# A change to a kernel

A Trainium2 kernel in Tile for eight cores. Each change is traced through the code before it is run; then its result is given, and at the end why.

## The inputs

From the reference program:

~~~python
kernel_name = 'mk_recurrent_d2_jaxref_r8_69b37c'
~~~

The reference program's inputs, by name, type and shape, before any split over the cores:

~~~text
L0_attn_x: bfloat16 [8, 512, 128]
L0_attn_Wq: bfloat16 [128, 128]
L0_attn_bq: bfloat16 [128]
L0_attn_Wk: bfloat16 [128, 128]
L0_attn_bk: bfloat16 [128]
L0_attn_Wv: bfloat16 [128, 128]
L0_attn_bv: bfloat16 [128]
L0_ffn_gate: bfloat16 [128, 8]
L0_ffn_W1: bfloat16 [8, 128, 256]
L0_ffn_b1: bfloat16 [8, 256]
L0_ffn_W2: bfloat16 [8, 256, 128]
L0_ffn_b2: bfloat16 [8, 128]
L1_attn_norm_w: bfloat16 [128]
L1_attn_in_proj_w: bfloat16 [512, 128]
L1_attn_conv_w: bfloat16 [256, 4]
L1_attn_conv_b: bfloat16 [256]
L1_attn_x_proj_w: bfloat16 [40, 256]
L1_attn_dt_proj_w: bfloat16 [256, 8]
L1_attn_dt_proj_b: bfloat16 [256]
L1_attn_A_log: bfloat16 [256, 16]
L1_attn_D: bfloat16 [256]
L1_attn_out_proj_w: bfloat16 [128, 256]
L1_ffn_centroids: bfloat16 [8, 128]
L1_ffn_gamma: bfloat16 [8, 128]
L1_ffn_beta: bfloat16 [8, 128]
L1_ffn_W1: bfloat16 [8, 512, 128]
L1_ffn_b1: bfloat16 [8, 512]
L1_ffn_W2: bfloat16 [8, 128, 512]
L1_ffn_b2: bfloat16 [8, 128]
~~~

## The kernel

This version passes the check below.

~~~python
import concourse.bass as bass
from concourse import mybir
from concourse.masks import make_identity
from contextlib import ExitStack
F32 = mybir.dt.float32
BF = mybir.dt.bfloat16
HF = mybir.dt.float16
AF = mybir.ActivationFunctionType
OP = mybir.AluOpType
AX = mybir.AxisListType
EPS = 1e-5
NEG = -1.0e30
T, D, TB = 512, 128, 4
E0, H0 = 8, 256
E1, F1 = 8, 512
DI, NS = 256, 16
def input_shard_spec():
    return {"L0_attn_x": (("core_a", "core_b", "hbm"), None, None)}
def kernel(tc, ins, outs):
    nc = tc.nc
    V, S, G, PE, SP = nc.vector, nc.scalar, nc.gpsimd, nc.tensor, nc.sync
    out = outs[0]
    with ExitStack() as ctx:
        cst = ctx.enter_context(tc.tile_pool(name="cst", bufs=1))
        wk = ctx.enter_context(tc.tile_pool(name="wk", bufs=1))
        rot = ctx.enter_context(tc.tile_pool(name="rot", bufs=4))
        pp = ctx.enter_context(tc.tile_pool(name="pp", bufs=1, space=bass.MemoryType.PSUM))
        flip, solo = [0], [False]
        def ps(name, tag=None, shape=(128, 512), dt=F32):
            if tag is None:
                flip[0] += 1
                tag = "pa" if solo[0] or flip[0] % 2 else "pb"
            bufs = {"pa": 3, "pb": 3, "acc": 2}[tag]
            return pp.tile(list(shape), dt, name=name, tag=tag, bufs=bufs)
        def sb(shape, dt, name, tag=None):
            return wk.tile(shape, dt, name=name, tag=tag or name)
        def con(shape, dt, name):
            return cst.tile(shape, dt, name=name)
        def mm(o, a, b, start=True, stop=True):
            PE.matmul(o, lhsT=a, rhs=b, start=start, stop=stop, skip_group_check=True)
        ctx.enter_context(tc.manual_schedule())
        S.preload_act_table_set("exp_and_others")
        wrm = con([128, T], BF, "wrm")
        V.memset(wrm[:], 0.0)
        def zpad(n, name, eng=V):
            t = con([128, n], BF, name)
            eng.memset(t[:], 0.0)
            return t
        vecs = zpad(128, "vecs")
        b20 = zpad(128, "b20")
        bvr = zpad(128, "bvr")
        idb = con([128, 128], BF, "idb")
        make_identity(nc, idb[:])
        cgb = zpad(128, "cgb")
        xpn = zpad(DI, "xpn")
        cbr = zpad(DI, "cbr")
        b11 = zpad(F1, "b11")
        b21 = zpad(128, "b21")
        nhalf = con([128, 4], F32, "nhalf")
        V.memset(nhalf[:], -0.5)
        xb = sb([128, TB, D], BF, "xb")
        gateb, wq, wkk, wv = con([128, E0], BF, "gateb"), con([128, 128], BF, "wq"), con([128, 128], BF, "wkk"), con([128, 128], BF, "wv")
        bqc = con([128, 1], BF, "bqc")
        w10 = con([128, E0, H0], BF, "w10")
        w20 = con([128, E0, 2, 128], BF, "w20")
        winp = con([128, 4, 128], BF, "winp")
        cwb = con([128, 2, 4], BF, "cwb")
        wout = con([128, DI], BF, "wout")
        dtp = con([128, 2, 8], BF, "dtp")
        alog = con([128, 2, NS], BF, "alog")
        w11t = con([128, 1, E1 * F1], BF, "w11t")
        w21t = con([128, 4, E1 * 128], BF, "w21t")
        SP.dma_start(out=xb[:].rearrange("p (h q) d -> p h (q d)", h=2), in_=ins["L0_attn_x"][0, :, :].rearrange("(h p q) d -> p h (q d)", h=2, q=2))
        S.dma_start(out=gateb[:], in_=ins["L0_ffn_gate"][:, :])
        SP.dma_start(out=wkk[:], in_=ins["L0_attn_Wk"][:, :])
        S.dma_start(out=wq[:], in_=ins["L0_attn_Wq"][:, :])
        S.dma_start(out=bqc[:], in_=ins["L0_attn_bq"][:].rearrange("(h o) -> h o", o=1))
        S.dma_start(out=wv[:], in_=ins["L0_attn_Wv"][:, :])
        G.dma_start(out=vecs[0:16, :], in_=ins["L0_ffn_b1"][:, :].rearrange("e (j h) -> (e j) h", h=128))
        G.dma_start(out=vecs[16:17, :], in_=ins["L1_attn_norm_w"][:].rearrange("(o h) -> o h", o=1))
        G.dma_start(out=vecs[17:19, :], in_=ins["L1_attn_dt_proj_b"][:].rearrange("(o h) -> o h", o=2))
        G.dma_start(out=vecs[19:21, :], in_=ins["L1_attn_D"][:].rearrange("(o h) -> o h", o=2))
        for q in range(2):
            SP.dma_start(out=w10[:, q * 4:q * 4 + 4, :], in_=ins["L0_ffn_W1"][q * 4:q * 4 + 4, :, :].rearrange("e d h -> d e h"))
        ones = con([128, T], BF, "ones")
        V.memset(ones[:], 1.0)
        SP.dma_start(out=bvr[0:1, :], in_=ins["L0_attn_bv"][:].rearrange("(o h) -> o h", o=1))
        SP.dma_start(out=cwb[:], in_=ins["L1_attn_conv_w"][:, :].rearrange("(i e) k -> e i k", e=128))
        SP.dma_start(out=cgb[0:8, :], in_=ins["L1_ffn_centroids"][:, :])
        SP.dma_start(out=cgb[8:16, :], in_=ins["L1_ffn_gamma"][:, :])
        SP.dma_start(out=cgb[16:24, :], in_=ins["L1_ffn_beta"][:, :])
        SP.dma_start(out=xpn[0:40, :], in_=ins["L1_attn_x_proj_w"][:, :])
        SP.dma_start(out=winp[:], in_=ins["L1_attn_in_proj_w"][:, :].rearrange("(i e) d -> e i d", e=128))
        SP.dma_start(out=dtp[:], in_=ins["L1_attn_dt_proj_w"][:, :].rearrange("(i e) k -> e i k", e=128))
        SP.dma_start(out=b20[0:8, :], in_=ins["L0_ffn_b2"][:, :])
        for q in range(2):
            SP.dma_start(out=w20[:, q * 4:q * 4 + 4, :, :], in_=ins["L0_ffn_W2"][q * 4:q * 4 + 4, :, :].rearrange("e (j h) d -> h e j d", h=128))
        SP.dma_start(out=wout[:], in_=ins["L1_attn_out_proj_w"][:, :])
        SP.dma_start(out=alog[:], in_=ins["L1_attn_A_log"][:, :].rearrange("(i e) k -> e i k", e=128))
        SP.dma_start(out=cbr[0:1, :], in_=ins["L1_attn_conv_b"][:].rearrange("(o h) -> o h", o=1))
        SP.dma_start(out=b11[0:8, :], in_=ins["L1_ffn_b1"][:, :])
        SP.dma_start(out=b21[0:8, :], in_=ins["L1_ffn_b2"][:, :])
        SP.dma_start_transpose(out=w11t[:], in_=ins["L1_ffn_W1"][:, :, :].rearrange("e f d -> (e f) d"))
        SP.dma_start_transpose(out=w21t[:], in_=ins["L1_ffn_W2"][:, :, :].rearrange("e d f -> (e d) f"))
        idh = con([128, 128], HF, "idh")
        G.tensor_copy(idh[:], idb[:])
        def warm(n, N=512):
            p = ps("pwarm", "acc")
            for _ in range(n):
                mm(p[:, 0:N], wrm[:, 0:128], wrm[:, 0:N])
        warm(5)
        def stats(dst, src, nm, tbs):
            st = sb([128, len(tbs), 6], F32, nm + "st%d" % tbs[0])
            for k, t in enumerate(tbs):
                V.bn_stats(st[:, k, :], src[:, t, :])
            for k, t in enumerate(tbs):
                V.bn_aggr(dst[:, t, :], st[:, k, :])
        mv0 = sb([128, TB, 2], F32, "mv0")
        stats(mv0, xb, "l0", range(TB))
        r0 = sb([128, TB], F32, "r0")
        ve0 = sb([128, TB], F32, "ve0")
        V.tensor_scalar(ve0[:], mv0[:, :, 1], EPS, None, op0=OP.add)
        G.tensor_tensor(r0[:], ve0[:], nhalf[:], op=OP.pow)
        negi = con([128, 128], BF, "negi")
        G.tensor_scalar(negi[:], idb[:], NEG, 1.0, op0=OP.mult, op1=OP.mult)
        id2 = con([128, 128, 2], HF, "id2")
        G.tensor_copy(id2[:], idb[:].unsqueeze(2).to_broadcast([128, 128, 2]))
        pxr = ps("pxr")
        for t in range(TB):
            mm(pxr[:, t * 128:(t + 1) * 128], xb[:, t, :], idb[:])
        warm(3, 256)
        xtr = sb([128, T], BF, "xtr")
        S.copy(xtr[:], pxr[:])
        xn = sb([128, TB, D], HF, "xn")
        for t in range(TB):
            V.tensor_scalar(xn[:, t, :], xb[:, t, :], mv0[:, t, 0:1], r0[:, t:t + 1], op0=OP.subtract, op1=OP.mult)
        plg = ps("plg")
        for t in range(TB):
            mm(plg[:, t * 8:t * 8 + 8], xtr[:, t * 128:(t + 1) * 128], gateb[:])
        mm(plg[:, 32:40], ones[:, 0:128], gateb[:])
        pm = ps("pm")
        mm(pm[:, 0:128], wq[:], wkk[:])
        mm(pm[:, 128:129], wkk[:], bqc[:])
        mqk = con([128, 128], HF, "mqk")
        S.mul(mqk[:], pm[:, 0:128], 1.0 / 128)
        ccol = con([128, 1], F32, "ccol")
        S.mul(ccol[:], pm[:, 128:129], 1.0 / 128)
        warm(4, 256)
        pxt = ps("pxt")
        for t in range(TB):
            mm(pxt[:, t * 128:(t + 1) * 128], xn[:, t, :], idh[:])
        xnt = sb([128, T], HF, "xnt")
        S.copy(xnt[:, 0:256], pxt[:, 0:256])
        V.tensor_copy(xnt[:, 256:512], pxt[:, 256:512])
        pm2 = ps("pm2")
        mm(pm2[:, 256:384], wv[:], idb[:])
        mm(pm2[:, 384:512], vecs[:], idb[:])
        vcol = con([128, 24], F32, "vcol")
        V.tensor_copy(vcol[:], pm2[:, 384:408])
        wvt = con([128, 128], HF, "wvt")
        S.copy(wvt[:], pm2[:, 256:384])
        def b3(a):
            return a.unsqueeze(2).to_broadcast([128, TB, 8])
        def gating():
            lg = sb([128, TB, 8], F32, "lg")
            V.tensor_tensor(lg[:], plg[:, 32:40].unsqueeze(1).to_broadcast([128, TB, 8]), b3(mv0[:, :, 0]), op=OP.mult)
            V.tensor_tensor(lg[:], plg[:, 0:32].rearrange("p (t e) -> p t e", e=8), lg[:], op=OP.subtract)
            m1 = sb([128, TB], F32, "m1")
            V.tensor_reduce(m1[:], lg[:], axis=AX.X, op=OP.max)
            dl = sb([128, TB, 8], F32, "dl")
            V.tensor_tensor(dl[:], lg[:], b3(m1[:]), op=OP.subtract)
            V.tensor_tensor(dl[:], dl[:], b3(r0[:]), op=OP.mult)
            ex0 = sb([128, TB, 8], F32, "ex0")
            S.activation(ex0[:], dl[:], AF.Exp)
            eq = sb([128, TB, 8], F32, "eq")
            V.tensor_scalar(eq[:], dl[:], 0.0, NEG, op0=OP.is_ge, op1=OP.mult)
            V.tensor_tensor(eq[:], eq[:], dl[:], op=OP.add)
            m2 = sb([128, TB], F32, "m2")
            V.tensor_reduce(m2[:], eq[:], axis=AX.X, op=OP.max)
            mk = sb([128, TB, 8], F32, "mk")
            V.tensor_tensor(mk[:], dl[:], b3(m2[:]), op=OP.is_ge)
            yield
            V.tensor_tensor(mk[:], mk[:], ex0[:], op=OP.mult)
            ssum = sb([128, TB], F32, "ssum")
            V.tensor_reduce(ssum[:], mk[:], axis=AX.X, op=OP.add)
            zsum = sb([128, TB], F32, "zsum")
            V.tensor_reduce(zsum[:], ex0[:], axis=AX.X, op=OP.add)
            V.scalar_tensor_tensor(ssum[:], zsum[:], 1e-12, ssum[:], op0=OP.mult, op1=OP.max)
            V.reciprocal(ssum[:], ssum[:])
            V.tensor_tensor(wgt[:], mk[:], b3(ssum[:]), op=OP.mult)
            V.tensor_copy(wgp[:, :, 0:8], wgt[:])
            yield
        wgt = sb([128, TB, 8], F32, "wgt")
        wgp = sb([128, TB, 128], HF, "wgp")
        G.memset(wgp[:], 0.0)
        ohp = sb([128, TB, 128], HF, "ohp")
        amp = sb([128, TB, 128], HF, "amp")
        G.memset(ohp[:], 0.0)
        G.memset(amp[:], 0.0)
        cdg = con([128, 2, 4, 128], BF, "cdg")
        cw32 = con([128, 2, 4], F32, "cw32")
        G.tensor_copy(cw32[:], cwb[:])
        for i in range(2):
            for k in range(4):
                G.tensor_scalar(cdg[:, i, k, :], idb[:], cw32[:, i, k:k + 1], 1.0, op0=OP.mult, op1=OP.mult)
        ddg = con([128, 2, 128], HF, "ddg")
        for i in range(2):
            G.tensor_scalar(ddg[:, i, :], idb[:], vcol[:, 19 + i:20 + i], 0.5, op0=OP.mult, op1=OP.mult)
        cvw = con([128, 2, 4, 128], HF, "cvw")
        zw, wot = con([128, 2, 128], HF, "zw"), con([128, 2, 128], HF, "wot")
        xpt = con([128, 2, 128], HF, "xpt")
        dtpt = con([128, DI], BF, "dtpt")
        cgt = con([128, 24], F32, "cgt")
        centh = con([128, 8], BF, "centh")
        wdt = con([128, 2, DI], HF, "wdt")
        dtpp = con([128, 2, 128], BF, "dtpp")
        G.memset(dtpp[:], 0.0)
        G.tensor_copy(dtpp[:, :, 0:8], dtp[:])
        xpz = con([128, DI], BF, "xpz")
        G.memset(xpz[:], 0.0)
        G.tensor_copy(xpz[0:8, :], xpn[0:8, :])
        G.memset(xpt[:], 0.0)
        def prep1():
            for i in range(2):
                p = ps("pcw")
                mm(p[:], winp[:, i, :], cdg[:, i, :, :].rearrange("p k d -> p (k d)"))
                V.tensor_scalar(cvw[:, i, :, :].rearrange("p k d -> p (k d)"), p[:], vcol[:, 16:17], None, op0=OP.mult)
        def prep2():
            p = ps("pzw")
            for i in range(2):
                mm(p[:, i * 128:(i + 1) * 128], winp[:, 2 + i, :], idb[:])
                mm(p[:, 256 + i * 128:384 + i * 128], wout[:, i * 128:(i + 1) * 128], idb[:])
            S.mul(zw[:].rearrange("p i d -> p (i d)"), p[:, 0:256], vcol[:, 16:17])
            S.mul(wot[:].rearrange("p i d -> p (i d)"), p[:, 256:512], 0.5)
            p = ps("pxp")
            for i in range(2):
                mm(p[:, i * 128:(i + 1) * 128], xpn[:, i * 128:(i + 1) * 128], idb[:])
                mm(p[:, 256 + i * 128:384 + i * 128], dtpp[:, i, :], idb[:])
            S.copy(dtpt[:], p[:, 256:512])
            S.mul(xpt[:, :, 0:40], p[:, 0:256].rearrange("p (i d) -> p i d", d=128)[:, :, 0:40], 0.5)
        def prep3():
            p = ps("pwd")
            for i in range(2):
                mm(p[:, i * 256:(i + 1) * 256], xpz[:, i * 128:(i + 1) * 128], dtpt[:])
            S.mul(wdt[:].rearrange("p i d -> p (i d)"), p[:], 0.5)
        def prep0():
            p = ps("pcg")
            mm(p[:, 0:128], cgb[:], idb[:])
            V.tensor_copy(cgt[:], p[:, 0:24])
        nega = con([128, 2, NS], F32, "nega")
        a0 = sb([128, E0, 2, T], HF, "a0", "big")
        l1n = [0]
        DV = (6, 8, 9, 11, 12, 14)
        def l1(n, dve=()):
            for _ in range(n):
                k = l1n[0]
                l1n[0] += 1
                e, j = k // 2, k % 2
                p = ps("pu0")
                mm(p[:], w10[:, e, j * 128:(j + 1) * 128], xnt[:])
                bcol = vcol[:, k:k + 1]
                if k in dve:
                    V.tensor_scalar(a0[:, e, j, :], p[:], bcol, 0.0, op0=OP.add, op1=OP.max)
                else:
                    S.activation(a0[:, e, j, :], p[:], AF.Relu, bias=bcol)
        warm(3, 256)
        pg = ps("pg")
        mm(pg[:], mqk[:], xnt[:])
        gT = sb([128, T], HF, "gT")
        S.activation(gT[:], pg[:], AF.Identity, bias=ccol[:])
        gt = gating()
        next(gt)
        l1(2)
        nmx = sb([128, TB], BF, "nmx")
        for lb in range(TB):
            sl = slice(lb * 128, (lb + 1) * 128)
            p = ps("psc")
            mm(p[:], gT[:, sl], xnt[:], True, False)
            mm(p[:, sl], idb[:], negi[:], False, True)
            V.tensor_reduce(nmx[:, lb:lb + 1], p[:], axis=AX.X, op=OP.max, negate=True)
        pvv = ps("pvv")
        for t in range(TB):
            sl = slice(t * 128, (t + 1) * 128)
            mm(pvv[:, sl], xnt[:, sl], wvt[:], True, False)
            mm(pvv[:, sl], ones[:, 0:128], bvr[:], False, True)
        v1 = sb([128, TB, 129], HF, "v1")
        G.memset(v1[:, :, 128:129], 1.0)
        S.copy(v1[:, :, 0:128], pvv[:].rearrange("p (t d) -> p t d", d=128))
        prep0()
        G.tensor_copy(centh[:], cgt[:, 0:8])
        w11g = con([128, E1, F1], HF, "w11g")
        bet8 = con([128, E1, 128], BF, "bet8")
        G.memset(bet8[:], 0.0)
        for e in range(E1):
            G.tensor_copy(bet8[:, e, e:e + 1], cgt[:, 16 + e:17 + e])
        b1f = con([128, F1], HF, "b1f")
        for e in range(E1):
            G.tensor_scalar(w11g[:, e, :], w11t[:, 0, e * F1:(e + 1) * F1], cgt[:, 8 + e:9 + e], 1.0, op0=OP.mult, op1=OP.mult)
        l1(3)
        next(gt)
        pt = sb([128, TB, T], HF, "pt", "pt")
        for mb in range(TB):
            sl = slice(mb * 128, (mb + 1) * 128)
            p = ps("pst")
            mm(p[:], xnt[:, sl], gT[:], True, False)
            mm(p[:, sl], idb[:], negi[:], False, False)
            for lb in range(TB):
                mm(p[:, lb * 128:(lb + 1) * 128], nmx[:, lb:lb + 1].to_broadcast([128, 128]), idb[:], False, lb == TB - 1)
            S.activation(pt[:, mb, :], p[:], AF.Exp)
            l1(2, DV)
        l1(3, DV)
        pwt = ps("pwt")
        for t in range(TB):
            mm(pwt[:, t * 128:(t + 1) * 128], wgp[:, t, :], idh[:])
        wgT = sb([128, T], HF, "wgT")
        S.copy(wgT[:], pwt[:])
        rs = sb([128, TB], F32, "rs")
        att = sb([128, TB, D], F32, "att")
        def att_out(k):
            if True:
                pk = ps("patt")
                for q in range(2):
                    lb = 2 * k + q
                    for mb in range(TB):
                        mm(pk[:, q * 129:(q + 1) * 129], pt[:, mb, lb * 128:(lb + 1) * 128], v1[:, mb, :], mb == 0, mb == TB - 1)
                pv3 = pk[:, 0:258].rearrange("p (t d) -> p t d", d=129)
                V.reciprocal(rs[:, 2 * k:2 * k + 2], pv3[:, :, 128])
                for q in range(2):
                    lb = 2 * k + q
                    V.tensor_scalar(att[:, lb, :], pv3[:, q, 0:128], rs[:, lb:lb + 1], 0.5, op0=OP.mult, op1=OP.mult)
        pmoe = ps("pmoe", "acc")
        x1 = sb([128, TB, D], F32, "x1")
        mv1 = sb([128, TB, 2], F32, "mv1")
        va = sb([128, TB], F32, "va")
        rr = sb([128, TB], F32, "rr")
        hn = sb([128, TB, D], HF, "hn")
        hnt = sb([128, T + 4], HF, "hnt")
        G.memset(hnt[:, 0:4], 0.0)
        hnr = hnt[:, 4:T + 4].rearrange("p (h c q) -> p h q c", h=2, q=2)
        th0 = sb([128, T], F32, "th0")
        pend = []
        def acc_flush(keep=0):
            while len(pend) > keep:
                t, hf, yw = pend.pop(0)
                sl = slice(t * 128, (t + 1) * 128)
                for e4 in range(4):
                    mm(pmoe[:, sl], idh[:], yw[:, e4, :], False, hf == 1 and e4 == 3)
        def moe0_tb(t, hook=None):
            sl = slice(t * 128, (t + 1) * 128)
            mm(pmoe[:, sl], wgT[:, sl], b20[:], t == 0, False)
            for hf in range(2):
                p = ps("py0")
                for e4 in range(4):
                    e = hf * 4 + e4
                    for j in range(2):
                        mm(p[:, e4 * 128:(e4 + 1) * 128], a0[:, e, j, sl], w20[:, e, j, :], j == 0, j == 1)
                acc_flush(1)
                if hook is not None and hf == 1:
                    hook()
                yw = rot.tile([128, 4, 128], HF, name="yw")
                if hf == 0:
                    V.tensor_tensor(yw[:], p[:].rearrange("p (e d) -> p e d", d=128),
                                    wgt[:, t, hf * 4:hf * 4 + 4].unsqueeze(2).to_broadcast([128, 4, 128]), op=OP.mult)
                else:
                    for e4 in range(4):
                        S.mul(yw[:, e4, :], p[:, e4 * 128:(e4 + 1) * 128], wgt[:, t, 4 + e4:5 + e4])
                pend.append((t, hf, yw))
        ve1 = sb([128, TB], F32, "ve1")
        rho = sb([128, TB], F32, "rho")
        xn1 = sb([128, TB, D], HF, "xn1")
        def x1_half(k):
            cs = slice(k * 256, (k + 1) * 256)
            ts = slice(2 * k, 2 * k + 2)
            S.activation(th0[:, cs], pmoe[:, cs], AF.Tanh, scale=0.5)
            xv = x1[:, ts, :].rearrange("p t d -> p (t d)")
            V.scalar_tensor_tensor(xv, th0[:, cs], 1.0, pmoe[:, cs], op0=OP.add, op1=OP.mult)
            V.tensor_tensor(xv, xv, att[:, ts, :].rearrange("p t d -> p (t d)"), op=OP.mult)
            V.tensor_tensor(xv, xv, xb[:, ts, :].rearrange("p t d -> p (t d)"), op=OP.add)
            stats(mv1, x1, "l1", [2 * k, 2 * k + 1])
            V.tensor_scalar(va[:, ts], mv1[:, ts, 1], 1.0 + EPS, EPS * EPS, op0=OP.mult, op1=OP.add)
            G.tensor_tensor(rr[:, ts], va[:, ts], nhalf[:, ts], op=OP.pow)
        def rho_half(k):
            ts = slice(2 * k, 2 * k + 2)
            G.tensor_scalar(ve1[:, ts], mv1[:, ts, 1], EPS, 1.0, op0=OP.add, op1=OP.mult)
            G.tensor_tensor(rho[:, ts], ve1[:, ts], nhalf[:, ts], op=OP.pow)
            G.tensor_tensor(rho[:, ts], rho[:, ts], va[:, ts], op=OP.mult)
            G.tensor_tensor(rho[:, ts], rho[:, ts], rr[:, ts], op=OP.mult)
            for t in (2 * k, 2 * k + 1):
                G.tensor_scalar(xn1[:, t, :], hn[:, t, :], rho[:, t:t + 1], 1.0, op0=OP.mult, op1=OP.mult)
        def hn_half(k):
            for t in (2 * k, 2 * k + 1):
                V.tensor_scalar(hn[:, t, :], x1[:, t, :], mv1[:, t, 0:1], rr[:, t:t + 1], op0=OP.subtract, op1=OP.mult)
        pht = [None]
        def ht_half(k):
            pht[0] = ps("pht")
            for t in (2 * k, 2 * k + 1):
                mm(pht[0][:, t * 128:(t + 1) * 128], hn[:, t, :], idh[:])
            S.copy(hnr[:, k, :, :], pht[0][:, k * 256:(k + 1) * 256].rearrange("p (b c) -> p b c", b=2))
        K = 256
        x1f = x1[:].rearrange("p t d -> p (t d)")
        xi, pdt, pcb, pzz, zth, cls, R = {}, {}, {}, {}, {}, {}, {}
        zs = sb([128, 2, T], HF, "zs")
        dlt = sb([128, 2, T], F32, "dlt")
        du = sb([128, 2, T], HF, "du")
        dut = sb([128, TB, DI], HF, "dut")
        bt = sb([128, 8, TB, 2], HF, "bt")
        bd = sb([128, 8, TB, 128, 2], HF, "bd", "big")
        crep = sb([128, NS, T], HF, "crep")
        mrep = sb([128, E1, T], HF, "mrep")
        oht = sb([128, T], HF, "oht")
        mx = sb([128, TB], F32, "mx")
        al = sb([128, TB], F32, "al")
        am = sb([128, TB, 8], F32, "am")
        amT = sb([128, T], HF, "amT")
        c40 = con([128, 1], F32, "c40")
        G.memset(c40[:], 40.0)
        def hs(k):
            return slice(k * K, (k + 1) * K)
        def front_a(k):
            p = ps("pz")
            for i in range(2):
                mm(p[:, i * K:(i + 1) * K], zw[:, i, :], hnt[:, 4 + k * K:4 + k * K + K])
            zth[k] = sb([128, 2 * K], HF, "zth%d" % k)
            S.activation(zth[k][:], p[:], AF.Tanh, scale=0.5)
            pzz[k] = p
            xi[k] = sb([128, 2, K], HF, "xi%d" % k)
            for i in range(2):
                p = ps("pxi", "pb")
                for c in range(4):
                    mm(p[:, 0:K], cvw[:, i, c, :], hnt[:, 1 + c + k * K:1 + c + k * K + K], c == 0, False)
                mm(p[:, 0:K], cbr[:, i * 128:(i + 1) * 128], ones[:, 0:K], False, True)
                th = rot.tile([128, K], F32, name="th")
                S.activation(th[:], p[:, 0:K], AF.Tanh, scale=0.5)
                V.scalar_tensor_tensor(xi[k][:, i, :], th[:], 1.0, p[:, 0:K], op0=OP.add, op1=OP.mult)
        def zcopy(k):
            zsb = sb([128, 2 * K], HF, "zsb%d" % k)
            S.copy(zsb[:], pzz[k][:])
            o = zs[:, :, hs(k)]
            z2 = zsb[:].rearrange("p (i c) -> p i c", i=2)
            G.tensor_tensor(o, zth[k][:].rearrange("p (i c) -> p i c", i=2), z2, op=OP.mult)
            G.tensor_tensor(o, o, z2, op=OP.add)
        def front_b(k):
            p = ps("pdt", "acc")
            for i in range(2):
                for j in range(2):
                    mm(p[:, i * K:(i + 1) * K], wdt[:, j, i * 128:(i + 1) * 128], xi[k][:, j, :], j == 0, j == 1)
            pdt[k] = p
            p = ps("pcb")
            for i in range(2):
                mm(p[:, 0:K], xpt[:, i, :], xi[k][:, i, :], i == 0, i == 1)
            for b in range(2):
                for i in range(2):
                    mm(p[:, K + b * 16:K + b * 16 + 16], xi[k][:, i, b * 128:(b + 1) * 128], xpt[:, i, 8:24], i == 0, i == 1)
            pcb[k] = p
        def softplus_a(k, i):
            cl = rot.tile([128, K], F32, name="cl")
            V.tensor_scalar(cl[:], pdt[k][:, i * K:(i + 1) * K], vcol[:, 17 + i:18 + i], 40.0, op0=OP.add, op1=OP.min)
            cls[k, i] = cl
        def softplus_e(k, i):
            S.activation(cls[k, i][:], cls[k, i][:], AF.Exp)
        def softplus_l(k, i):
            S.activation(cls[k, i][:], cls[k, i][:], AF.Ln, bias=1.0)
        cdr = nc.dram_tensor("cdr", [2, NS, K], HF)
        mdr = nc.dram_tensor("mdr", [2, E1, K], HF)
        def bc_out(k):
            csb = sb([128, K], HF, "csb%d" % k)
            S.copy(csb[0:40, :], pcb[k][0:40, 0:K])
            SP.dma_start(out=cdr[k, :, :], in_=csb[24:40, :])
            for q in range(2):
                SP.dma_start(out=crep[:, q * 8:(q + 1) * 8, hs(k)], in_=cdr[k, q * 8:(q + 1) * 8, :].partition_broadcast(128))
        def b_out(k):
            V.tensor_copy(bt[:, :, 2 * k:2 * k + 2, :], pcb[k][:, K:K + 32].rearrange("p (b a c) -> p a b c", b=2, c=2))
        def mk_bd(sp):
            V.tensor_tensor(bd[:, sp, :, :, :], id2[:].unsqueeze(1).to_broadcast([128, TB, 128, 2]),
                            bt[:, sp, :, :].unsqueeze(2).to_broadcast([128, TB, 128, 2]), op=OP.mult)
        def delta(k, i):
            V.scalar_tensor_tensor(dlt[:, i, hs(k)], pdt[k][:, i * K:(i + 1) * K], vcol[:, 17 + i:18 + i], cls[k, i][:], op0=OP.add, op1=OP.max)
            V.scalar_tensor_tensor(du[:, i, hs(k)], dlt[:, i, hs(k)], 0.5, xi[k][:, i, :], op0=OP.mult, op1=OP.mult)
        def dut_t(k, i):
            p = ps("pdu")
            for b in range(2):
                t = 2 * k + b
                mm(p[:, b * 128:(b + 1) * 128], du[:, i, t * 128:(t + 1) * 128], idh[:])
            S.copy(dut[:, 2 * k:2 * k + 2, i * 128:(i + 1) * 128], p[:, 0:K].rearrange("p (t d) -> p t d", d=128))
        def route_a1(k):
            R["psc", k] = ps("psc1")
            for b in range(2):
                mm(R["psc", k][:, b * 8:b * 8 + 8], hnr[:, k, b, :], centh[:])
        def route_a2(k):
            ts = slice(2 * k, 2 * k + 2)
            sc = R["psc", k][:, 0:16].rearrange("p (t e) -> p t e", e=8)
            V.tensor_reduce(mx[:, ts], sc, axis=AX.X, op=OP.max)
            V.tensor_tensor(ohp[:, ts, 0:8], sc, mx[:, ts].unsqueeze(2).to_broadcast([128, 2, 8]), op=OP.is_ge)
        def route_b(k):
            p = ps("poh")
            for b in range(2):
                mm(p[:, b * 128:(b + 1) * 128], ohp[:, 2 * k + b, :], idh[:])
            S.copy(oht[:, hs(k)].rearrange("p (c b) -> p b c", b=2), p[:, 0:K].rearrange("p (b c) -> p b c", b=2))
            SP.dma_start(out=mdr[k, :, :], in_=oht[0:8, hs(k)])
            SP.dma_start(out=mrep[:, :, hs(k)], in_=mdr[k, :, :].partition_broadcast(128))
        def chain_r():
            V.tensor_tensor(al[:], rho[:], mx[:], op=OP.mult)
            V.tensor_scalar(al[:], al[:], -1.0, 80.0, op0=OP.mult, op1=OP.min)
            yield
            S.activation(al[:], al[:], AF.Exp)
            yield
            yield
            V.tensor_scalar(al[:], al[:], 1.0, None, op0=OP.add)
            V.reciprocal(al[:], al[:])
            V.tensor_tensor(am[:], ohp[:, :, 0:8], b3(al[:]), op=OP.mult)
            V.tensor_copy(amp[:, :, 0:8], am[:])
            yield
            yield
            p = ps("pam")
            for t in range(TB):
                mm(p[:, t * 128:(t + 1) * 128], amp[:, t, :], idh[:])
            S.copy(amT[:], p[:])
        def chain_f():
            softplus_l(0, 1)
            softplus_a(1, 1)
            yield
            softplus_e(1, 1)
            softplus_l(1, 1)
            delta(0, 1)
            yield
            dut_t(0, 1)
            yield
            delta(1, 1)
            yield
            dut_t(1, 1)
        def b1fold():
            p = ps("pb1")
            for e in range(E1):
                mm(p[:], bet8[:, e, :], w11t[:, 0, e * F1:(e + 1) * F1], e == 0, False)
                if e == 1:
                    yield
            mm(p[:], idb[:], b11[:], False, True)
            S.copy(b1f[:], p[:])
        def chain_m():
            xm = sb([128, E1, T], HF, "xm")
            for e in range(0, E1, 2):
                V.tensor_tensor(xm[:, e:e + 2, :], hnt[:, 4:T + 4].unsqueeze(1).to_broadcast([128, 2, T]), mrep[:, e:e + 2, :], op=OP.mult)
                yield
            a1 = sb([128, 4, T], HF, "a1")
            n = 0
            for f in range(4):
                p = ps("pu1")
                for e in range(E1):
                    mm(p[:], w11g[:, e, f * 128:(f + 1) * 128], xm[:, e, :], e == 0, False)
                    n += 1
                    if n % 3 == 0:
                        yield
                mm(p[:], b1f[:, f * 128:(f + 1) * 128], oht[:], False, True)
                S.activation(a1[:, f, :], p[:], AF.Relu)
            yield
            acc = ps("pffn", "acc")
            a1r = a1[:].rearrange("p f (h c q) -> p f h q c", h=2, q=2)
            pend = []
            def flush(keep):
                while len(pend) > keep:
                    t, hf, yw = pend.pop(0)
                    for e4 in range(4):
                        mm(acc[:, t * 128:(t + 1) * 128], idh[:], yw[:, e4, :], False, hf == 1 and e4 == 3)
            for t in range(TB):
                sl = slice(t * 128, (t + 1) * 128)
                for hf in range(2):
                    p = ps("py1")
                    for f in range(4):
                        mm(p[:], a1r[:, f, t // 2, t % 2, :], w21t[:, f, hf * 512:(hf + 1) * 512], f == 0, f == 3)
                        if f == 1:
                            flush(1)
                            yield
                    if hf == 0:
                        mm(acc[:, sl], amT[:, sl], b21[:], t == 0, False)
                        mm(acc[:, sl], idh[:], xn1[:, t, :], False, False)
                    yw = rot.tile([128, 4, 128], HF, name="yw")
                    for e4 in range(4):
                        S.mul(yw[:, e4, :], p[:, e4 * 128:(e4 + 1) * 128], am[:, t, hf * 4 + e4:hf * 4 + e4 + 1])
                    pend.append((t, hf, yw))
                    yield
            flush(1)
            yield
            flush(0)
            yield
            sg = sb([128, T], F32, "sg")
            S.activation(sg[:], acc[:], AF.Relu, bias=c40[:])
            S.activation(sg[:], sg[:], AF.Exp, scale=-1.0, bias=c40[:])
            yield
            S.activation(sg[:], sg[:], AF.Ln, bias=1.0)
            S.activation(sg[:], sg[:], AF.Exp, scale=-1.0)
            yield
            yield
            g1 = sb([128, T], F32, "g1")
            V.tensor_tensor(g1[:], acc[:], sg[:], op=OP.mult)
            R["g1"] = g1
        pbs, das, hcs, py = {}, {}, {}, {}
        N = 2 * NS
        yz = sb([128, 2, T], HF, "yz")
        yzr = yz[:].rearrange("p i (h c q) -> p i h q c", h=2, q=2)
        def stage_a(u):
            i, s_ = divmod(u, NS)
            da = rot.tile([128, T], F32, name="da", bufs=5)
            S.activation(da[:], dlt[:, i, :], AF.Exp, scale=nega[:, i, s_:s_ + 1])
            das[u] = da
        def stage_b(u):
            i, s_ = divmod(u, NS)
            pb = ps("pb", "pb")
            for t in range(TB):
                mm(pb[:, t * 128:(t + 1) * 128], dut[:, t, i * 128:(i + 1) * 128], bd[:, s_ // 2, t, :, s_ % 2])
            pbs[u] = pb
        def stage_s(u):
            i, s_ = divmod(u, NS)
            h = rot.tile([128, T], HF, name="h", bufs=6)
            V.tensor_tensor_scan(h[:], das.pop(u)[:], pbs.pop(u)[:], 0.0, op0=OP.mult, op1=OP.add)
            hc = rot.tile([128, T], HF, name="hc", bufs=8)
            (V if u == N - 1 else G).tensor_tensor(hc[:], h[:], crep[:, s_, :], op=OP.mult)
            hcs[u] = hc
        def stage_y(u):
            i, s_ = divmod(u, NS)
            if s_ == 0:
                py[i] = ps("py", "acc")
                for k in range(2):
                    mm(py[i][:, hs(k)], ddg[:, i, :], xi[k][:, i, :], k == 0, False)
            mm(py[i][:], idh[:], hcs.pop(u)[:], False, s_ == NS - 1)
        every, mine = {}, {}
        for k in range(2):
            every[k] = sb([128, 8, K], BF, "every%d" % k)
            mine[k] = sb([128, K], BF, "mine%d" % k)
        prep1()
        moe0_tb(0)
        att_out(0)
        att_out(1)
        moe0_tb(1)
        prep2()
        moe0_tb(2, lambda: x1_half(0))
        prep3()
        moe0_tb(3)
        hn_half(0)
        acc_flush()
        solo[0] = True
        ht_half(0)
        bf = b1fold()
        next(bf)
        x1_half(1)
        S.activation(nega[:], alog[:], AF.Exp)
        V.tensor_scalar(nega[:], nega[:], -1.0, None, op0=OP.mult)
        front_a(0)
        for _ in bf:
            pass
        route_a1(0)
        zcopy(0)
        hn_half(1)
        front_b(0)
        ht_half(1)
        route_a2(0)
        route_b(0)
        bc_out(0)
        rho_half(0)
        softplus_a(0, 0)
        softplus_a(0, 1)
        softplus_e(0, 0)
        softplus_e(0, 1)
        b_out(0)
        front_a(1)
        S.preload_act_table_set("natural_log_exp_and_others")
        softplus_l(0, 0)
        route_a1(1)
        warm(3, 256)
        route_a2(1)
        front_b(1)
        softplus_a(1, 0)
        b_out(1)
        softplus_e(1, 0)
        softplus_l(1, 0)
        route_b(1)
        mk_bd(0)
        delta(0, 0)
        dut_t(0, 0)
        delta(1, 0)
        bc_out(1)
        stage_a(0)
        dut_t(1, 0)
        stage_a(1)
        zcopy(1)
        rho_half(1)
        LAG, AHEAD = 4, 3
        stage_b(0)
        stage_b(1)
        mk_bd(1)
        stage_a(2)
        stage_b(2)
        chains = [chain_f(), chain_r(), chain_m()]
        m_from = 3
        with tc.collective(replica_groups=[list(range(8))], shared_outs=[every[0][:], every[1][:]], sems=2) as cc:
            for u in range(N):
                stage_s(u)
                if u < 12 and u % 2 == 0:
                    mk_bd(u // 2 + 2)
                if u + AHEAD < N:
                    stage_a(u + AHEAD)
                next(chains[0], None)
                next(chains[1], None)
                if u >= m_from:
                    next(chains[2], None)
                    if u >= 8 and u % 4 == 0:
                        next(chains[2], None)
                if u - LAG >= 0:
                    stage_y(u - LAG)
                if u - LAG == NS:
                    V.tensor_tensor(yz[:, 0, :], py[0][:], zs[:, 0, :], op=OP.mult)
                if u + AHEAD < N:
                    stage_b(u + AHEAD)
            for _ in chains[2]:
                pass
            po = ps("po", "pb")
            for t in range(TB):
                sl = slice(t * 128, (t + 1) * 128)
                mm(po[:, sl], idh[:], xn1[:, t, :], t == 0, False)
                mm(po[:, sl], yzr[:, 0, t // 2, t % 2, :], wot[:, 0, :], False, False)
            for u in range(N - LAG, N):
                stage_y(u)
            x1f = x1[:].rearrange("p t d -> p (t d)")
            x2 = sb([128, T], F32, "x2")
            for k in range(2):
                V.tensor_tensor(yz[:, 1, hs(k)], py[1][:, hs(k)], zs[:, 1, hs(k)], op=OP.mult)
            for k in range(2):
                for b in range(2):
                    t = 2 * k + b
                    mm(po[:, t * 128:(t + 1) * 128], yzr[:, 1, k, b, :], wot[:, 1, :], False, True)
                V.tensor_tensor(x2[:, hs(k)], po[:, hs(k)], R["g1"][:, hs(k)], op=OP.mult)
                V.tensor_tensor(mine[k][:], x2[:, hs(k)], x1f[:, hs(k)], op=OP.add)
                cc.remote_dma_broadcast_einops(every[k][:], mine[k][:], remote_sem=cc.sems[k], repeat="R p f -> S p R f")
                cc.wait_inc(cc.sems[k], 16, acquire=[every[k][:]])
            for k in range(2):
                SP.dma_start(out=out[:, k * K:(k + 1) * K, :].rearrange("r (p q) d -> p r (q d)", q=2), in_=every[k][:])
~~~

## The check

Each version is built for the chip and then run in the instruction-level simulator with its race detector on. The run must end, and the outputs must be finite and agree with the reference within bounds. A version can fail by a data race, a semaphore race, a deadlock, NaN or inf, wrong values, a read of memory that it has not written, or a refusal by the build. The simulator fills memory that was never written with NaN and refuses most reads of bytes that still belong to an earlier tile. Tile gives a tile its slot at its first write; tiles of one tag take their slots in the order in which the code first writes them, while other ready work may be reordered; a deadlock over slots is found when the kernel is built.

## Change 1, to the kernel above

~~~diff
--- before.py
+++ after.py
@@ -379,13 +379,13 @@
             stats(mv1, x1, "l1", [2 * k, 2 * k + 1])
             V.tensor_scalar(va[:, ts], mv1[:, ts, 1], 1.0 + EPS, EPS * EPS, op0=OP.mult, op1=OP.add)
             G.tensor_tensor(rr[:, ts], va[:, ts], nhalf[:, ts], op=OP.pow)
-        def rho_half(k):
-            ts = slice(2 * k, 2 * k + 2)
-            G.tensor_scalar(ve1[:, ts], mv1[:, ts, 1], EPS, 1.0, op0=OP.add, op1=OP.mult)
-            G.tensor_tensor(rho[:, ts], ve1[:, ts], nhalf[:, ts], op=OP.pow)
-            G.tensor_tensor(rho[:, ts], rho[:, ts], va[:, ts], op=OP.mult)
-            G.tensor_tensor(rho[:, ts], rho[:, ts], rr[:, ts], op=OP.mult)
-            for t in (2 * k, 2 * k + 1):
+        def rho_both():
+            G.tensor_scalar(ve1[:], mv1[:, :, 1], EPS, 1.0, op0=OP.add, op1=OP.mult)
+            G.tensor_tensor(rho[:], ve1[:], nhalf[:], op=OP.pow)
+            G.tensor_tensor(rho[:], rho[:], va[:], op=OP.mult)
+            G.tensor_tensor(rho[:], rho[:], rr[:], op=OP.mult)
+        def xn1_all():
+            for t in range(TB):
                 G.tensor_scalar(xn1[:, t, :], hn[:, t, :], rho[:, t:t + 1], 1.0, op0=OP.mult, op1=OP.mult)
         def hn_half(k):
             for t in (2 * k, 2 * k + 1):
@@ -655,7 +655,7 @@
         route_a2(0)
         route_b(0)
         bc_out(0)
-        rho_half(0)
+        rho_both()
         softplus_a(0, 0)
         softplus_a(0, 1)
         softplus_e(0, 0)
@@ -672,17 +672,18 @@
         b_out(1)
         softplus_e(1, 0)
         softplus_l(1, 0)
+        zcopy(1)
         route_b(1)
+        warm(8, 256)
         mk_bd(0)
         delta(0, 0)
         dut_t(0, 0)
+        warm(4, 256)
         delta(1, 0)
         bc_out(1)
         stage_a(0)
         dut_t(1, 0)
         stage_a(1)
-        zcopy(1)
-        rho_half(1)
         LAG, AHEAD = 4, 3
         stage_b(0)
         stage_b(1)
@@ -690,7 +691,7 @@
         stage_a(2)
         stage_b(2)
         chains = [chain_f(), chain_r(), chain_m()]
-        m_from = 3
+        m_from = 2
         with tc.collective(replica_groups=[list(range(8))], shared_outs=[every[0][:], every[1][:]], sems=2) as cc:
             for u in range(N):
                 stage_s(u)
@@ -702,8 +703,12 @@
                 next(chains[1], None)
                 if u >= m_from:
                     next(chains[2], None)
-                    if u >= 8 and u % 4 == 0:
+                    if u >= 7 and u % 3 == 1:
                         next(chains[2], None)
+                if u < 6:
+                    warm(2, 256)
+                if u == 6:
+                    xn1_all()
                 if u - LAG >= 0:
                     stage_y(u - LAG)
                 if u - LAG == NS:
~~~

### Trace

1. Hunks in order.
 - `rho_half(k)` splits into `rho_both()` (full-width Pool work on `ve1`, `rho`) and `xn1_all()` (Pool writes of `xn1`).
 - `rho_both()` replaces `rho_half(0)` after `bc_out(0)`.
 - `zcopy(1)` moves up before `route_b(1)`; it reads `pzz[1]` (tag "pa") and writes `zsb1`, `zs`.
 - `warm(8, 256)` and `warm(4, 256)` are added; each makes one "acc" PSUM tile. `rho_half(1)` goes.
 - `m_from` becomes 2, and the extra `chain_m` trip falls on `u >= 7 and u % 3 == 1`.
 - `warm(2, 256)` runs for u = 0..5, and `xn1_all()` runs at u = 6.

2. `rho_both` reads `mv1[:, :, 1]`, `va[:]`, `rr[:]`, both halves. Is half 1 written by then? `x1_half(1)` comes after `ht_half(0)`, well before `bc_out(0)`, and runs `stats(mv1, ..., [2, 3])`, the write of `va` and the Pool power into `rr`. All shapes are [128, 4], as is `nhalf`. All operands are SBUF, so Pool may touch them. The strided `mv1[:, :, 1]` has 4 elements per partition. Every byte has its writer earlier under the same name.

3. `rho` is next read by `chain_r`: `V.tensor_tensor(al[:], rho[:], mx[:], ...)` on its first trip, u = 0. `rho_both` is earlier in the text, and `mx` is complete after `route_a2(1)`. Tile draws the Pool-to-Vector edge.

4. Is `xn1` written before its first read? `hn_half(0)` and `hn_half(1)` both precede the loop. `chain_m` reads `xn1[:, t, :]` after the "py1" group. Counting its trips: 4 end in the `xm` loop; 32 matmuls in threes give 10 more (trips 5 to 14); trip 15 ends at the bare `yield`; trip 16 opens `acc` and yields at f == 1 before the read. Trip 17 reads `xn1[:, 0, :]`. Trips by u: u = 2..6 gives 5, u = 7 gives 7, 9 gives 9, 10 gives 11, 12 gives 13, 13 gives 15, 14 gives 16, 15 gives 17. So the first read is traced at u = 15 against the write at u = 6. The later read into `po` is also safe.

5. `amT` and `am`: `chain_r` writes `am` on trip 4 (u = 3) and `amT` on trip 6 (u = 5), both before u = 15. `mrep` for the first `xm` product at u = 2 comes from the two `route_b` DMAs, traced before the loop. The earlier start costs only a possible wait.

6. `zcopy(1)`: `pzz[1]` and `zth[1]` come from `front_a(1)`, which precedes. The PSUM operand is read by `S.copy`, which is legal for ScalarE, and Pool then sees only `zsb1`, `zth1` and `zs`. Moving it earlier frees a "pa" slot sooner, so it adds no pressure.

7. Now the "acc" tag, with bufs = 2. Who holds the two slots when `warm(8, 256)` is reached? `pmoe` has its last reads in `x1_half(1)`, before `front_b(0)`. `front_b(0)` makes `pdt[0]`: one slot. The older `warm(3, 256)` takes the other and has no reader, so it is released after its matmuls. `front_b(1)` makes `pdt[1]`, which takes that second slot. Both slots are now held by `pdt[0]` and `pdt[1]`.

8. When do these tiles end? `pdt[0]` is read by `softplus_a(0, 0)`, `softplus_a(0, 1)`, `delta(0, 0)` and last by `delta(0, 1)`, which stands in `chain_f` after its first `yield`, so it is traced at u = 1. `pdt[1]` is last read by `delta(1, 1)`, after the third `yield`, at u = 3. The new `warm(8, 256)` comes before `mk_bd(0)`, long before the loop. Its first `mm(p[:, 0:256], ...)` must therefore wait for `delta(0, 1)` on Vector.

9. Can Vector reach `delta(0, 1)` without PE getting past this warm? In text order Vector has `mk_bd(0)`, `delta(0, 0)`, `delta(1, 0)`, `mk_bd(1)`, then `stage_s(0)` at u = 0. That scan reads `pbs.pop(0)`, written by `stage_b(0)`. `stage_b(0)` is on PE after `warm(8, 256)`, as are `dut_t(0, 0)` and `dut_t(1, 0)`, whose output `dut` it needs. So the cycle is: `warm(8)` waits for `delta(0, 1)`; `delta(0, 1)` stands behind `stage_s(0)` on Vector; `stage_s(0)` waits for `stage_b(0)`; `stage_b(0)` stands behind `warm(8)` on PE.

10. Could reordering break it? `delta(0, 1)` itself needs only `pdt[0]`, `vcol`, `xi[0]` and `cls[0, 1]`, which comes from `softplus_l(0, 1)` on ScalarE; none depends on the warm as data. Under a free scheduler Vector could run it ahead of the scan, and the warm would get its slot. But the kernel opens `tc.manual_schedule()` before any of this work, and its hand-interleaved stages and idle-filling warm calls fit engines that keep text order. The Trainium skill (PSUM) states that the ScalarE and VectorE queues are strict FIFO and that matmuls start and complete in program order, so once the streams are in text order nothing on the chip breaks the ring. The body of `manual_schedule` is not printed; only its name and this use speak for text order.

11. The older placements under the same reading: `warm(3, 256)` sat between `pdt[0]` and `pdt[1]`, with one slot free. `py[0]` is first written at u = 4, after `delta(0, 1)` at u = 1 and `delta(1, 1)` at u = 3. `py[1]` at u = 20 waits for the `yz` product of `py[0]`, which on Vector follows only `stage_s(20)`, whose `pb` was issued earlier on PE. So all the older "acc" uses fit text order, while the new one does not.

12. The other new warms: `warm(4, 256)` and the `warm(2, 256)` of u = 0 also come before `delta(0, 1)` and would stall in the same way. Those of u = 4 and 5 come after both `pdt` tiles end and need only one slot beside `py[0]`. They are harmless.

13. Weighing: the `rho`, `xn1`, `zcopy` and `chain_m` moves all close. The slot ring of steps 7 to 9 is independent of timing if the engines keep text order, and it is met before the first scan. The forecast is a deadlock over the "acc" slots, expected at the build; the remaining doubt is whether the scheduler may lift `delta(0, 1)` over the scan.

Verdict before the run: it deadlocks (chance of passing: 17 in 100).

### Result

The version deadlocked.

~~~text
concourse.bass_interp.DeadlockException: Deadlock detected!
Tile pwarm_863 (needed by I-864, InstMatmult from kernel.py::40) is waiting for a slot of tag 'acc' of pool 'pp' (bufs=2); all of that tag's slots are held by pdt_761, pdt_836.
If the tiles on a line above must be live at the same time, raise bufs= for their tag or give some of them another tag.
Core 0, ins I-865, InstMatmult from kernel.py::40 deadlocked waiting for instruction I-864, InstMatmult from kernel.py::40 to start in instruction I-865
Core 0, ins I-866, InstMatmult from kernel.py::40 deadlocked waiting for instruction I-865, InstMatmult from kernel.py::40 to start in instruction I-866
Core 0, ins I-878, InstTensorCopy from kernel.py::484 deadlocked waiting for instruction I-877, InstMatmult from kernel.py:
~~~

## Trying a fix

Steps 7 to 9 found this fault. `pwarm_863` is the tile of `warm(8, 256)`; `pdt_761` and `pdt_836` are `pdt[0]` and `pdt[1]`, filling "acc" (bufs=2). Step 12 names its siblings. The repair keeps the warms but gives them "pa", where only `pcb[1]` stays live across the first two.

~~~diff
--- before.py
+++ after.py
@@ -105,6 +105,6 @@
         idh = con([128, 128], HF, "idh")
         G.tensor_copy(idh[:], idb[:])
-        def warm(n, N=512):
-            p = ps("pwarm", "acc")
+        def warm(n, N=512, tag="acc"):
+            p = ps("pwarm", tag)
             for _ in range(n):
                 mm(p[:, 0:N], wrm[:, 0:128], wrm[:, 0:N])
@@ -675,9 +675,9 @@
         zcopy(1)
         route_b(1)
-        warm(8, 256)
+        warm(8, 256, "pa")
         mk_bd(0)
         delta(0, 0)
         dut_t(0, 0)
-        warm(4, 256)
+        warm(4, 256, "pa")
         delta(1, 0)
         bc_out(1)
@@ -707,5 +707,5 @@
                         next(chains[2], None)
                 if u < 6:
-                    warm(2, 256)
+                    warm(2, 256, "pa")
                 if u == 6:
                     xn1_all()
~~~

The new warms no longer wait for a `pdt` tile. In "pa" (bufs=3) they meet `pcb[1]`, the short `pdu` tiles and `pam`; each of the latter ends at its ScalarE copy, and `pu1` opens only at u = 6. At most three slots are needed, so no new ring forms. `pffn` now opens at u = 14, but `py[1]` still waits only for `py[0]`. A hidden second fault remains the small risk. Chance of passing: 91 in 100.

The patched version passed the check.

The run confirms that the kernel builds and passes with the new warms in "pa"; the patched version was not run on a chip. It cures the fault and keeps every part of the change. These warms now share three slots with `pcb[1]`, `pdu` and `pam`. The call that makes `pffn` stands at u = 14, but the tile takes its slot at its first write, on trip 17 at u = 15. No run shows whether `warm(4, 256)` or the warms of u = 0 to 5 needed the new tag by themselves.

## Why change 1 failed

The rule comes from the message: a tile waits while all slots of its tag are held. That the engines keep the written order is suggested by `manual_schedule`, whose body is not printed, and fits the result. Before the change, the last warm ahead of the loop, `warm(3, 256)`, ran before `front_b(1)`, with one "acc" slot free, and no warm stood inside the loop.

On a chip. The build stops while the instructions are being ordered, so no program exists and nothing reaches a chip.

The trace in hindsight. The forecast was right, and steps 7 to 9 decided it.

Step 4's count holds: trip 16 yields at f == 1, trip 17 makes the first read of `xn1`, and u = 15 gives trip 17.

Step 10 rested on the unprinted body of `manual_schedule`; the result shows that `delta(0, 1)` was not lifted ahead to free the slot. Step 12 is wrong about the `warm(2, 256)` of u = 0. It would wait for `delta(0, 1)`, but in text order that read stands behind `stage_s(0)` and `stage_s(1)`, whose `pb` tiles PE fills before the loop, and the other Vector work ahead of it needs nothing that PE issues after this warm, so no ring closes. `warm(4, 256)` does close one, because `dut_t(1, 0)` and `stage_b(0)` come after it on PE. Neither claim was run by itself, since the patched version moves all the new warms to "pa". Its pass bears out the verdict of step 13 that the other moves close.

To carry over. When a change adds a tile of a shared tag, count the tiles of that tag live at that point and find each one's last use. If they fill every slot, and each last use must wait, through data or engine order, for work that the new tile's own engine issues after the new tile's first write, no slot comes free. If one of them is not the new tile's first write itself and waits in no way, through a slot of another tag either, for that write or for work behind it, the new tile only waits.
